# A change to a kernel

A Trainium2 kernel in raw Bass. Each change is traced through the code before it is run; then its result is given, and at the end why.

## The inputs

From the reference program:

~~~python
kernel_name = 'mk_xattn_ffn_d4_seqx_r8_612d60'
~~~

The reference program's inputs, by name, type and shape:

~~~text
x: float32 [8, 128, 128]
ctx_1024: float32 [8, 128, 128]
L0_xattn_wq_w: float32 [128, 128]
L0_xattn_wq_b: float32 [128]
L0_xattn_wk_w: float32 [128, 128]
L0_xattn_wk_b: float32 [128]
L0_xattn_wv_w: float32 [128, 128]
L0_xattn_wv_b: float32 [128]
L0_xattn_wo_w: float32 [128, 128]
L0_xattn_wo_b: float32 [128]
L0_ffn_Wg: float32 [128, 8]
L0_ffn_gamma: float32 [8, 128]
L0_ffn_beta: float32 [8, 128]
L0_ffn_W1: float32 [8, 128, 512]
L0_ffn_b1: float32 [8, 512]
L0_ffn_W2: float32 [8, 512, 128]
L0_ffn_b2: float32 [8, 128]
L1_xattn_Wk: float32 [128, 128]
L1_xattn_bk: float32 [128]
L1_xattn_Wv: float32 [128, 128]
L1_xattn_bv: float32 [128]
L1_xattn_Wq: float32 [16, 128, 128]
L1_xattn_bq: float32 [16, 128]
L1_xattn_Wo: float32 [2048, 128]
L1_xattn_bo: float32 [128]
L1_xattn_Wg: float32 [128, 512]
L1_xattn_bg: float32 [512]
L1_xattn_Wl: float32 [128, 512]
L1_xattn_bl: float32 [512]
L1_xattn_Wm: float32 [512, 128]
L1_xattn_bm: float32 [128]
L1_xattn_g1: float32 [128]
L1_xattn_b1: float32 [128]
L1_xattn_g2: float32 [128]
L1_xattn_b2: float32 [128]
L1_ffn_Wg: float32 [128, 16]
L1_ffn_bg: float32 [16]
L1_ffn_bias: float32 [16]
L1_ffn_W1: float32 [16, 128, 256]
L1_ffn_b1: float32 [16, 256]
L1_ffn_W2: float32 [16, 256, 128]
L1_ffn_b2: float32 [16, 128]
L2_xattn_Wq: float32 [128, 128]
L2_xattn_bq: float32 [128]
L2_xattn_Wk: float32 [128, 128]
L2_xattn_bk: float32 [128]
L2_xattn_Wv: float32 [128, 128]
L2_xattn_bv: float32 [128]
L2_xattn_Wo: float32 [128, 128]
L2_xattn_bo: float32 [128]
L2_ffn_router_w: float32 [8, 128]
L2_ffn_w_gate: float32 [8, 128, 512]
L2_ffn_w_up: float32 [8, 128, 512]
L2_ffn_w_down: float32 [8, 512, 128]
L3_xattn_w_sim: float32 [384]
L3_xattn_b_sim: float32 [1]
L3_xattn_W_qv: float32 [512, 128]
L3_xattn_b_qv: float32 [128]
L3_ffn_router_w: float32 [8, 128]
L3_ffn_router_b: float32 [8]
L3_ffn_w1: float32 [8, 128, 512]
L3_ffn_b1: float32 [8, 512]
L3_ffn_w2: float32 [8, 512, 128]
L3_ffn_b2: float32 [8, 128]
L3_ffn_gamma: float32 [128]
L3_ffn_beta: float32 [128]
~~~

## The kernel

This version passes the check below. Parts that the changes do not touch are left out, as marked.

~~~python
import concourse.bass as bass
from concourse import mybir
from contextlib import ExitStack
NB, P, D = 8, 128, 128
T = NB * P
H = 16
DH = D // H
E0, F0 = 8, 512
E1, F1 = 16, 256
E2, F2 = 8, 512
F3 = 512
FM = 512
# ... lines 13 to 15 left out
COLS, ROWS, SQS = {}, {}, {}
def _place(table, names):
    at = 0
# ... lines 19 to 31 left out
    for step in range(groups):
# ... lines 33 to 38 left out
    for stage, n, back in stages(order, groups, True, False):
# ... lines 40 to 46 left out
    for stage, n, back in stages(order, groups, False, True):
# ... lines 48 to 51 left out
        self.eng, self.sem, self.n = eng, sem, 0
    def one(self):
        self.n += 1
        return 1
# ... lines 56 to 60 left out
def build(nc, x_in, ctx_in, ctxT_in, cols_in, rows_in, sq_in, w0_in, w1q_in, w1o_in, w1m_in, w1_in,
# ... lines 62 to 69 left out
    with ctx:
        def sb(name, shape, dt=F32):
            return ctx.enter_context(nc.sbuf_tensor(name, shape, dt))
        def sem(name):
            return ctx.enter_context(nc.semaphore(name))
# ... lines 75 to 89 left out
        h_hi = sb("hidden_hi", [P, 8, 512], F32R)
        h_lo = sb("hidden_lo", [P, 8, 512], F32R)
        scratch = sb("scratch", [P, 10, 512])
        hT_all = sb("hidden", [P, 2, 4, 512])
# ... lines 94 to 111 left out
        w_in = sb("weights_in", [P, 1024])
        w_hi = sb("weights_in_hi", [P, 2, 1024], F32R)
# ... lines 114 to 117 left out
        cw_wide = scratch[:, 0:4, :].rearrange("p (s a) t -> p s (a t)", s=2)
        h_full = hT_all[:, :, :, :].rearrange("p a c t -> p (a c) t")
        h_hi32 = h_hi[:, :, :].bitcast(F32)
# ... lines 121 to 171 left out
        def col(name, i=0, n=1):
            at = COLS[name][0] + i
            return cols[:, bass.ds(at, n)] if not isinstance(at, int) else cols[:, at:at + n]
# ... lines 175 to 183 left out
        bank = [banks[i // 2][:, i % 2, :] for i in range(8)]
# ... lines 185 to 197 left out
        w_in_loaded = sem("w_in_loaded")
# ... lines 199 to 265 left out
        input_hi_ready = sem("input_hi_ready")
        w_in_ready = [sem("w_in_ready0"), sem("w_in_ready1")]
        w_in_free = [sem("w_in_free0"), sem("w_in_free1")]
        w_out_free = [sem("w_out_free0"), sem("w_out_free1")]
        y_done = sem("y_done")
        y_free = sem("y_free")
# ... lines 272 to 277 stand in the diff
        lo_ready_pool = sem("lo_ready_pool")
        outputs_done = sem("outputs_done")
        outputs_read = sem("outputs_read")
        w2_rounded = sem("w2_rounded")
        w2_split = sem("w2_split")
        cw_turned = sem("cw_turned")
        cw_rows_ready = sem("cw_rows_ready")
        cw_stored = sem("cw_stored")
        cw_wide_loaded = [sem("cw_wide_loaded0"), sem("cw_wide_loaded1")]
# ... lines 287 to 318 left out
        class FFN:
            def __init__(self, experts, width, gated, first, bias, up_bias):
                self.E, self.FC, self.gated = experts, width // P, gated
                self.first, self.bias, self.up_bias = first, bias, up_bias
            def w1(self, part, sub, fc):
                return part[:, sub, fc * P:(fc + 1) * P]
            def up(self, part, sub, fc):
                at = self.FC * P + fc * P
                return part[:, sub, at:at + P]
            def w2(self, sub, fc):
                return w_out[:, sub, fc * D:(fc + 1) * D]
            def in_columns(self):
                return (2 if self.gated else 1) * self.FC * P
            def columns(self):
                return self.in_columns() + self.FC * D
            def hidden_bank(self, n, k):
                return k % 3 if self.gated else (self.FC * n + k) % 4
# ... lines 336 to 338 left out
                return 6 + n % 2 if self.gated else 4 + n
        ffn0 = FFN(E0, F0, False, ACT.Relu, "b1_0", None)
        mlp1 = FFN(1, FM, True, ACT.Relu, "bg1", "bl1")
        class Experts(FFN):
            def __init__(self, experts, width, gated, first, bias, before, cw_rows):
                super().__init__(experts, width, gated, first, bias, None)
# ... lines 345 to 383 stand in the diff
                return self.at["read"] + step + 1
            def split_count(self, e):
                return self.at["w2"] + e - 1
            def wide_count(self, e):
                return 16 * (self.at["wide"] + e // 2)
        cw_rows1 = nc.dram_tensor("cw_rows1", [E1, T], F32).ap()
        cw_rows2 = nc.dram_tensor("cw_rows2", [E2, T], F32).ap()
        ffn1 = Experts(E1, F1, False, ACT.Relu, "b1_1", None, cw_rows1)
        ffn2 = Experts(E2, F2, True, ACT.Silu, None, ffn1, cw_rows2)
        ffn3 = FFN(1, F3, False, ACT.Relu, "b1_3", None)
        def halves(eng, order, f, close, between={}, before_last=None, after_first=None):
            groups, iterations = (2, 1) if f.E == 1 else (4, f.E // 2)
            last = order[-1][0]
            for stage, n, back in stages(order, groups, True, False):
# ... lines 398 to 403 left out
            if iterations > 1:
                with eng.Fori(1, iterations) as i:
                    for stage, n, back in stages(order, groups, True, True):
# ... lines 407 to 414 left out
        def _(sp):
            sp.dma_start(x[:, :, :], x_in).then_inc(x_loaded, 16)
            sp.dma_start(ctxT[:, :], ctxT_in).then_inc(ctx_loaded, 16)
            first = SQS["wk1"][0]
            sp.dma_start(sq[:, 0:first], sq_in[:, 0:first]).then_inc(sq_loaded, 16)
            sp.dma_start(cols[:, :], cols_in).then_inc(cols_loaded, 16)
            sp.dma_start(rows[:, :], rows_in.broadcast_to([P, ROWS["end"]])).then_inc(rows_loaded, 16)
            sp.dma_start(sq[:, first:SQS["end"]], sq_in[:, first:SQS["end"]]).then_inc(sq_rest_loaded, 16)
            sp.dma_start(b2_0[:, :], b2_0_in).then_inc(b2_loaded, 16)
            sp.dma_start(b2_1[:, :], b2_1_in).then_inc(b2_loaded, 16)
            sp.sem_inc(w_loaded_free, 1)
            for sub in range(2):
                sp.sem_inc(w_out_free[sub], 1)
            def load_weights(source, f, sub):
                cut, end = f.in_columns(), f.columns()
                sp.wait_ge(w_loaded_free, 1)
                sp.sem_inc(w_loaded_free, -1)
                sp.dma_start(w_in[:, 0:cut], source[:, 0:cut]).then_inc(w_in_loaded, 16)
                sp.wait_ge(w_out_free[sub], 1)
                sp.sem_inc(w_out_free[sub], -1)
                sp.dma_start(w_out[:, sub, 0:end - cut], source[:, cut:end]).then_inc(w_out_loaded[sub], 16)
            def load_experts(source, f):
                with sp.Fori(0, f.E // 2) as i:
                    for sub in range(2):
                        load_weights(source[bass.ds(2 * i + sub, 1), :, :]
                                     .rearrange("e p n -> p (e n)"), f, sub)
            def load_mixed(source, f):
                cut, end = f.in_columns(), f.columns()
                def load_first(e):
                    sp.wait_ge(w_loaded_free, 1)
                    sp.sem_inc(w_loaded_free, -1)
                    sp.dma_start(w_in[:, 0:cut], source[e, :, 0:cut]).then_inc(w_in_loaded, 16)
                def load_second(e):
                    if e < 2:
                        sp.wait_ge(w_out_free[e], 1)
                        sp.sem_inc(w_out_free[e], -1)
                    elif e < 4:
                        sp.wait_ge(outputs_done, f.outputs_count(2 * e - 3))
                    else:
                        sp.wait_ge(w2_split, f.split_count(e - 2))
                    sp.dma_start(w_out[:, e % 2, 0:end - cut], source[e, :, cut:end])\
# ... lines 456 to 462 stand in the diff
                    load_first(e)
                    load_second(e)
                load_first(2)
                load_first(3)
                load_second(2)
                sp.wait_ge(cw_rows_ready, f.at["turned"] + 2)
                sp.dma_start(f.cw_rows, cwT[0:f.E, :]).then_inc(cw_stored, 16)
                sp.wait_ge(cw_stored, 16)
                sp.sem_inc(cw_stored, -16)
# ... lines 472 to 474 left out
                for e in range(4, f.E):
# ... lines 476 to 479 left out
            sp.dma_start(wq1[:, :, :], w1q_in).then_inc(w1_attn_loaded, 16)
            sp.dma_start(wo1[:, :, :], w1o_in).then_inc(w1_attn_loaded, 16)
            load_weights(w1m_in, mlp1, 0)
            load_mixed(w1_in, ffn1)
            sp.dma_start(ctx_tok[:, :, :], ctx_in).then_inc(ctx_tok_loaded, 16)
            load_mixed(w2_in, ffn2)
            load_weights(w3_in, ffn3, 0)
            for half in range(2):
                sp.wait_ge(result_ready, 1)
                sp.sem_inc(result_ready, -1)
                four = slice(4 * half, 4 * half + 4)
                sp.dma_start(out[:, four, :], x[:, four, :]).then_inc(store_done, 16)
            sp.wait_ge(store_done, 32)
        @block.gpsimd
        def _(pool):
# ... lines 495 to 532 left out
            def narrow_attention(prune):
                pool.wait_ge(qkv_ready_pool, 1)
                pool.sem_inc(qkv_ready_pool, -1)
                def spread_queries_keys(it, n):
# ... lines 537 to 550 left out
                    pool.tensor_tensor(q_b_lo[:, at, :], qT[:, tok], q_b_hi[:, at, :],
                                       ALU.subtract).then_inc(st.sem, st.one())
# ... lines 553 to 598 left out
            def split_weights(f, sub):
                n = slice(0, f.in_columns())
                pool.wait_ge(w_in_loaded, 16)
                pool.sem_inc(w_in_loaded, -16)
                pool.wait_ge(w_in_free[sub], 1)
                pool.sem_inc(w_in_free[sub], -1)
                pool.tensor_scalar(w_hi[:, sub, n], w_in[:, n], 1.0, None, ALU.mult)\
                    .then_inc(st.sem, st.one())
                pool.wait_ge(st.sem, st.n)
                pool.tensor_tensor(w_lo[:, sub, n], w_in[:, n], w_hi[:, sub, n], ALU.subtract)\
                    .then_inc(st.sem, st.one())
                pool.wait_ge(st.sem, st.n)
                pool.sem_inc(w_in_ready[sub], 1)
                pool.sem_inc(w_loaded_free, 1)
                st.close()
# ... lines 614 to 625 stand in the diff
                    pool.sem_inc(w_in_ready[e % 2], 1)
                    pool.sem_inc(w_loaded_free, 1)
                def split_second(e):
                    n = slice(0, f.FC * D)
                    pool.wait_ge(w2_rounded, f.split_count(e))
                    pool.tensor_tensor(w2_lo[:, e % 2, n], w_out[:, e % 2, n], w2_hi[:, e % 2, n], ALU.subtract)\
                        .then_inc(w2_split, 1)
# ... lines 633 to 656 stand in the diff
                pool.sem_inc(rows_wanted, -1)
                pool.tensor_tensor(mv[:, :, :], xm[:, :, :], row_b("bm1"), ALU.add).then_inc(rows_added, 1)
                pool.tensor_tensor(x[:, :, :], x[:, :, :], row_b("be2"), ALU.add).then_inc(rows_added, 1)
            def split_other_experts(f):
                split_weights(f, 1)
                with pool.Fori(1, f.E // 2):
                    for sub in range(2):
                        split_weights(f, sub)
            def wide_attention():
                def self_products(it, n):
# ... lines 667 to 669 left out
                    pool.tensor_tensor(qmk[:, n % 2, :, :], qh[:, n % 2, :, :],
                                       qT[:, tok][:, None, :].broadcast_to([P, 4, P]), ALU.mult)\
                        .then_inc(qmk_ready, 1)
                def self_values(it, n):
                    pool.wait_ge(self_w_ready, 1)
                    pool.sem_inc(self_w_ready, -1)
                    pool.tensor_tensor(mva[:, n % 2, :, :],
                                       mv[:, bass.ds(2 * it + n // 4, 1), :].broadcast_to([P, 4, D]),
                                       self_w[:, n % 2, :, None].broadcast_to([P, 4, D]), ALU.mult)\
# ... lines 679 to 707 left out
        def _(act):
            st = Steps(act, act_steps)
            def evacuate_transposed(dst, also=(), split=False, at=0):
                for half in range(2):
                    act.wait_ge(transposed, 1)
                    act.sem_inc(transposed, -1)
                    tokens = slice(half * 512, (half + 1) * 512)
                    act.activation(dst[:, tokens], bank[at + half][:, :], ACT.Copy).then_inc(st.sem, st.one())
# ... lines 716 to 725 left out
            def enter_halves(f):
                def take(half):
                    act.wait_ge(transposed, 1)
                    act.sem_inc(transposed, -1)
                    tokens = slice(half * 512, (half + 1) * 512)
                    source = bank[f.output_bank(half)][:, :]
                    act.activation(in_hi[:, 0, tokens], source, ACT.Copy).then_inc(st.sem, st.one())
                    act.activation(xnT[:, tokens], source, ACT.Copy).then_inc(st.sem, st.one())
# ... lines 734 to 738 left out
            def narrow_attention(prune):
                def exps(it, n):
                    act.wait_ge(neg_max_ready, 1)
                    act.sem_inc(neg_max_ready, -1)
                    for i in range(8):
                        h = 8 * (n % 2) + i
                        act.activation(prob[:, n // 2 % 2, h, :], b8(n % 3)[:, i, :], ACT.Exp,
                                       bias=neg_max8[:, n % 4, i:i + 1],
# ... lines 747 to 765 left out
            def wide_attention():
# ... lines 767 to 771 left out
                def copy_headsT(it, n):
                    act.wait_ge(headsT_done, 1)
                    act.sem_inc(headsT_done, -1)
                    act.activation(headsT[:, n % 2, :, :], b4(5), ACT.Copy).then_inc(headsT_ready, 1)
# ... lines 776 to 794 left out
            def ffn(f, enter=True):
                tokens_in = enter_halves(f) if enter else None
                def hidden(i, n):
                    half, e = n % 2, 2 * i + n // 2
                    for fc in range(f.FC):
# ... lines 800 to 803 left out
                        kw = {"bias": col(f.bias, e * f.FC + fc)} if f.bias else {}
                        act.activation(hT[:, half, fc, :], bank[f.hidden_bank(n, fc)][:, :], f.first, **kw)\
# ... lines 806 to 808 left out
                order = [(hidden, range(4), 0)]
                halves(act, order, f, st.close, {2: router_exp} if f.E > 1 else {})
            def mixed(f):
                tokens_in = enter_halves(f)
                def first_layer(s, fc):
                    e, j = s // 2, f.slot(s, fc)
                    if s >= f.ring:
                        act.wait_ge(outputs_done, f.outputs_count(s - f.ring))
                    act.wait_ge(hidden_done, f.hidden_count(s, fc))
                    kw = {"bias": col(f.bias, e * f.FC + fc)} if f.bias else {}
                    act.activation(h_full[:, j, :], bank[f.hidden_bank(s, fc)][:, :], f.first, **kw)\
                        .then_inc(first_ready, 1)
# ... lines 821 to 829 stand in the diff
                    act.sem_inc(w_out_loaded[e % 2], -16)
                    if e >= 4:
                        act.wait_ge(outputs_done, f.outputs_count(2 * e - 3))
                    act.activation(w2_hi[:, e % 2, n], w_out[:, e % 2, n], ACT.Copy).then_inc(w2_rounded, 1)
                def copy_weights():
                    for half in range(2):
                        act.wait_ge(cw_turned, f.at["turned"] + half + 1)
                        act.activation(cwT[0:f.E, half * 512:(half + 1) * 512],
                                       bank[f.turned[half]][0:f.E, :], ACT.Copy).then_inc(cw_rows_ready, 1)
                for s in range(f.plain):
                    if s == 2:
                        router_exp()
                    for fc in range(f.FC):
# ... lines 843 to 866 stand in the diff
                    act.wait_ge(outputs_done, f.outputs_count(f.steps - 2 + half))
                    act.activation(y_feat[:, 4 * half:4 * half + 4, :], b4(f.sums[half]), ACT.Copy)\
                        .then_inc(sums_ready, 1)
            act.wait_ge(cols_loaded, 16)
            evacuate_transposed(xnT)
# ... lines 872 to 883 left out
            for g in range(2):
                act.wait_ge(x3_neg, 1)
                act.sem_inc(x3_neg, -1)
                for i in range(4):
                    b = 4 * g + i
                    act.activation(prob[:, 0, b, :], b4(g)[:, i, :], ACT.Exp,
                                   bias=neg_max[:, g, i:i + 1], accum_out=z[:, 0, b:b + 1])\
# ... lines 891 to 901 left out
        def _(pe):
# ... lines 903 to 922 left out
            def split_products(o, left, right, start, stop):
                mm(o, left(LOW), right(HIGH), start=start, stop=False)
                mm(o, left(HIGH), right(LOW), start=False, stop=False)
                return mm(o, left(HIGH), right(HIGH), start=False, stop=stop)
# ... lines 927 to 1103 left out
            def ffn(f, b2=None, source=None, router=None):
                def hidden(i, n):
                    first = isinstance(i, int) and i == 0
# ... lines 1107 to 1119 left out
                    tokens = slice(half * 512, (half + 1) * 512)
                    for fc in range(f.FC):
# ... lines 1122 to 1127 left out
                        at_bank = f.hidden_bank(n, fc)
# ... lines 1129 to 1137 left out
                def output(i, n):
# ... lines 1139 to 1146 left out
                    for t in range(4):
                        tokens = slice(t * P, (t + 1) * P)
# ... lines 1149 to 1155 left out
                def routing():
# ... lines 1157 to 1159 left out
                    if router is not None:
                        route(router, f.E, xnT)
                halves(pe, [(hidden, range(4), 0), (output, range(4), 1)], f, lambda: None, {0: routing},
                       (lambda: bias_products(b2, f.E)) if b2 else None,
                       (lambda: turn_weights(f.E)) if b2 else None)
                pe.wait_ge(y_free, y_banks)
                pe.sem_inc(y_free, -y_banks)
            def mixed(f, b2, source, router):
                def hidden(s):
                    sub, half = s // 2 % 2, s % 2
                    if s == 0:
                        transpose_half(0, source, f.output_bank(0))
                    if s == 1 and f.FC == 2:
                        transpose_half(1, source, f.output_bank(1))
                    if half == 0:
                        pe.wait_ge(w_in_ready[sub], 1)
                        pe.sem_inc(w_in_ready[sub], -1)
                    if s < 2:
                        pe.wait_ge(input_ready, 1)
                        pe.sem_inc(input_ready, -1)
                    tokens = slice(half * 512, (half + 1) * 512)
# ... lines 1181 to 1200 stand in the diff
                        m.then_inc(hidden_done, 1)
                def routing():
                    pe.wait_ge(feat_ready, 2)
                    pe.sem_inc(feat_ready, -2)
                    route(router, f.E, xnT, f.logits)
                def turn_weights():
# ... lines 1207 to 1210 left out
                    for half in range(2):
                        if f.gated and half == 1:
                            pe.wait_ge(outputs_read, f.read_count(0))
                        for i in range(4):
                            t = pe.transpose(b4(f.turned[half])[0:f.E, i, :], cw[:, 4 * half + i, 0:f.E],
                                             ident[:, :])
                        t.then_inc(cw_turned, 1)
                def plain_output(s):
# ... lines 1219 to 1222 left out
                    if f.gated:
                        pe.wait_ge(gated_ready, f.gated_count(s, f.FC - 1))
                        if s in (1, 2):
                            pe.wait_ge(cw_rows_ready, f.at["turned"] + s)
                        if s == 3:
                            pe.wait_ge(outputs_read, f.read_count(1))
                    else:
                        pe.wait_ge(first_ready, f.first_count(s, f.FC - 1))
                        if s >= 2:
                            pe.wait_ge(outputs_read, f.read_count(s - 2))
                    for t in range(4):
                        for fc in range(f.FC):
                            m = mm(b4(f.plain_banks[s])[:, t, :], h_full[:, f.slot(s, fc), t * P:(t + 1) * P],
                                   f.w2(sub, fc), start=(fc == 0), stop=(fc == f.FC - 1))
                    m.then_inc(outputs_done, 1)
                def output(s):
                    e, half = s // 2, s % 2
                    o, opening, last = bank[f.sums[half]][:, :], s < f.plain + 2, s >= f.steps - 2
                    if half == 0:
                        pe.wait_ge(w2_split, f.split_count(e))
                    if opening:
                        pe.wait_ge(cw_rows_ready, f.at["turned"] + 2)
                        if f.gated:
                            pe.wait_ge(outputs_read, f.read_count(2 + half))
                    if opening and b2:
# ... lines 1248 to 1266 stand in the diff
                for s in range(f.steps + f.lag):
                    if s < f.steps:
                        hidden(s)
                    if s == 1:
                        routing()
                    if s == 2 and f.gated:
                        turn_weights()
                    if f.lag <= s < f.lag + f.plain:
                        plain_output(s - f.lag)
                    elif s >= f.lag + f.plain:
                        output(s - f.lag)
                    if s == f.plain - 1 and not f.gated:
                        turn_weights()
                for half in range(2):
                    pe.wait_ge(sums_ready, f.at["sums"] + half + 1)
# ... lines 1282 to 1383 left out
        def _(dve):
# ... lines 1385 to 1399 left out
            def norm_apply(half, src, dst, give=None, gamma=None, shift=None, meanwhile=None):
# ... lines 1401 to 1411 left out
                for b in batches:
                    if gamma:
                        dve.scalar_tensor_tensor(dst[:, b, :], src[:, b, :], rstd[:, b:b + 1], shift(b),
                                                 ALU.mult, ALU.add).then_inc(st.sem, st.one())
                    else:
                        dve.tensor_scalar(dst[:, b, :], src[:, b, :], mean_var[:, b, 0:1], rstd[:, b:b + 1],
                                          ALU.subtract, ALU.mult).then_inc(st.sem, st.one())
# ... lines 1419 to 1431 left out
            def add_row_to_x(name):
                dve.tensor_tensor(x[:, :, :], x[:, :, :], row_b(name), ALU.add).then_inc(st.sem, st.one())
# ... lines 1434 to 1436 left out
            def copy_projected(dst, at, bias, scale):
                for half in range(2):
                    dve.wait_ge(projected, 1)
                    dve.sem_inc(projected, -1)
                    dve.tensor_scalar(dst[:, half * 512:(half + 1) * 512], bank[at + half][:, :],
                                      col(bias), scale, ALU.add, ALU.mult).then_inc(st.sem, st.one())
# ... lines 1443 to 1455 left out
            def narrow_attention(prune):
# ... lines 1457 to 1481 left out
                def scale_out(it, n):
# ... lines 1483 to 1488 left out
                    dve.tensor_tensor(attT[:, n // 2 * P:n // 2 * P + P], out_copy[:, at, :],
                                      bank[7][:, 256:256 + P], ALU.mult).then_inc(st.sem, st.one())
# ... lines 1491 to 1509 left out
                def rank(it, n):
                    dve.wait_ge(ranked_done, 1)
                    dve.sem_inc(ranked_done, -1)
                    dve.tensor_scalar(ranked[:, 0:P], bank[7][0:2 * H, P - 1::-1][:, 0:P], -1.0, None,
                                      ALU.mult).then_inc(st.sem, st.one())
# ... lines 1515 to 1533 left out
                def keep_values(it, n):
# ... lines 1535 to 1538 left out
                    dve.tensor_tensor(v_kept[:, :, :, :].rearrange("p b h c -> p (b h) c"),
                                      v_wide[:, :, :, :].rearrange("p b h c -> p (b h) c"),
                                      bank[7][:, 0:2 * H][:, :, None].broadcast_to([P, 2 * H, 32]),
                                      ALU.mult).then_inc(st.sem, st.one())
# ... lines 1543 to 1558 left out
            def attention_output():
                dve.wait_ge(x_bias_ready, 1)
                dve.sem_inc(x_bias_ready, -1)
                for half in range(2):
# ... lines 1563 to 1565 left out
                    dve.tensor_tensor(part, part, b4(2 + half), ALU.add).then_inc(st.sem, st.one())
# ... lines 1567 to 1569 left out
            def wide_attention():
# ... lines 1571 to 1581 left out
                def maxima(it, n):
# ... lines 1583 to 1590 left out
                    dve.tensor_scalar(neg_max[:, n, :], m, -SC1, None, ALU.mult).then_inc(st.sem, st.one())
                    dve.wait_ge(st.sem, st.n)
                    dve.scalar_tensor_tensor(self_arg[:, n % 2, :], own, SC1, neg_max[:, n, :],
                                             ALU.mult, ALU.add).then_inc(st.sem, st.one())
# ... lines 1595 to 1636 left out
            def route(experts, biases, give=(), at=7):
# ... lines 1638 to 1649 left out
                for b in range(NB):
                    dve.max(best[:, b, :], logits[:, b, 0:experts]).then_inc(st.sem, st.one())
# ... lines 1652 to 1663 left out
                dve.tensor_scalar(w_a[:, :], gap_exp[:, :], 1.0, None, ALU.add).then_inc(st.sem, st.one())
# ... lines 1665 to 1667 left out
                dve.tensor_tensor(w_b[:, :], w_a[:, :], gap_exp[:, :], ALU.mult).then_inc(st.sem, st.one())
                full = [P, NB, experts]
# ... lines 1670 to 1685 left out
            def copy_weights(experts):
                dve.wait_ge(cwT_done, 1)
                dve.sem_inc(cwT_done, -1)
                for half in range(2):
                    dve.tensor_copy(cwT[0:experts, half * 512:(half + 1) * 512],
                                    bank[4 + half][0:experts, :]).then_inc(st.sem, st.one())
# ... lines 1692 to 1694 left out
            def add_biases():
                dve.wait_ge(bias_done, 1)
                dve.sem_inc(bias_done, -1)
                for half in range(2):
                    part = x[:, 4 * half:4 * half + 4, :]
                    dve.tensor_tensor(part, part, b4(4 + half), ALU.add).then_inc(st.sem, st.one())
                dve.wait_ge(st.sem, st.n)
                dve.sem_inc(y_free, 2)
            def split_input(half):
                tokens = slice(half * 512, (half + 1) * 512)
                dve.wait_ge(input_hi_ready, 1)
                dve.sem_inc(input_hi_ready, -1)
                dve.tensor_tensor(in_lo[:, 0, tokens], xnT[:, tokens], in_hi[:, 0, tokens],
                                  ALU.subtract).then_inc(input_ready, 1)
            def scaled_input(e, sub):
                for half in range(2):
                    tokens = slice(half * 512, (half + 1) * 512)
                    for part in (in_hi, normed):
                        dve.tensor_scalar(part[:, sub, tokens], kT[:, tokens], col("gamma0", e),
                                          col("beta0", e), ALU.mult, ALU.add).then_inc(st.sem, st.one())
                    dve.wait_ge(st.sem, st.n)
                    dve.tensor_tensor(in_lo[:, sub, tokens], normed[:, sub, tokens],
                                      in_hi[:, sub, tokens], ALU.subtract).then_inc(input_ready, 1)
            def ffn(f, finish, between={}, before_last=None):
                def gate(i, n):
                    half = n % 2
                    for fc in range(f.FC):
# ... lines 1722 to 1725 left out
                        h, up = hT[:, half, fc, :], bank[3 + f.hidden_bank(n, fc)][:, :]
# ... lines 1727 to 1729 left out
                        else:
                            dve.tensor_tensor(h, up, h, ALU.mult).then_inc(h_ready, 1)
# ... lines 1732 to 1741 left out
                order = [(output, range(4), 1)]
                if f is ffn0:
                    order.insert(0, (next_input, (0, 2), 0))
                if f.gated:
                    order.insert(0, (gate, range(4), 0))
                st.close()
                halves(dve, order, f, st.close, between, before_last)
            def combine(e, n, ps):
                for t in range(4):
                    b = 4 * (n % 2) + t
                    dve.scalar_tensor_tensor(x[:, b, :], ps[:, t, :], cw[:, b, bass.ds(e, 1)],
# ... lines 1753 to 1787 stand in the diff
                    dve.wait_ge(st.sem, st.n)
# ... lines 1789 to 1809 stand in the diff
                        plain_output(s - f.lag)
            def add_sums(half):
                f_half = slice(4 * half, 4 * half + 4)
                dve.wait_ge(sums_turned, 1)
                dve.sem_inc(sums_turned, -1)
                dve.tensor_tensor(x[:, f_half, :], x[:, f_half, :], b4(half), ALU.add)\
                    .then_inc(st.sem, st.one())
                dve.wait_ge(st.sem, st.n)
            def residual_into(dst):
                def finish(e, n, ps):
                    part = dst[:, 4 * n:4 * n + 4, :]
                    dve.tensor_tensor(part, part, ps, ALU.add).then_inc(st.sem, st.one())
# ... lines 1822 to 1847 left out
            def weights0():
                route(E0, [], give=[cw_ready])
                dve.tensor_tensor(cw_sum[:, :], w_a[:, :], w_b[:, :], ALU.add).then_inc(st.sem, st.one())
                dve.wait_ge(st.sem, st.n)
                for b in range(NB):
                    dve.scalar_tensor_tensor(x[:, b, :], xn[:, b, :], cw_sum[:, b:b + 1], x[:, b, :],
                                             ALU.mult, ALU.add).then_inc(st.sem, st.one())
# ... lines 1855 to 1870 left out
            dve.tensor_tensor(xn[:, :, :], xn[:, :, :], row_b("bo1"), ALU.add).then_inc(st.sem, st.one())
# ... lines 1872 to 1908 left out
            def add_features(banks):
                dve.wait_ge(st.sem, st.n)
                for half in range(2):
# ... lines 1912 to 1914 left out
                    dve.tensor_tensor(part, part, b4(banks + half), ALU.add).then_inc(st.sem, st.one())
# ... lines 1916 to 1988 left out
            dve.tensor_tensor(normed[:, 0, :], xnT[:, :], kT[:, :], ALU.mult).then_inc(st.sem, st.one())
# ... lines 1990 to 2001 left out
            dve.tensor_tensor(mv[:, :, :], xn[:, :, :], row_b("b2_3"), ALU.add).then_inc(st.sem, st.one())
# ... lines 2003 to 2060 left out
~~~

## The check

Each version is built for the chip and then run in the instruction-level simulator with its race detector on. The run must end, and the outputs must be finite and agree with the reference within bounds. A version can fail by a data race, a semaphore race, a deadlock, NaN or inf, wrong values, a read of memory that it has not written, or a refusal by the build. The simulator fills memory that was never written with NaN and refuses most reads of bytes that still belong to an earlier tile.

## Change 1, to the kernel above

~~~diff
--- before.py
+++ after.py
@@ -272,6 +272,9 @@
         hidden_done = sem("hidden_done")
         first_ready = sem("first_ready")
         gated_ready = sem("gated_ready")
+        scaled_ready = sem("scaled_ready")
+        full_ready = sem("full_ready")
+        w1_rounded = sem("w1_rounded")
         weighted_ready = sem("weighted_ready")
         hi_ready = sem("hi_ready")
         lo_ready = sem("lo_ready")
@@ -345,39 +348,46 @@
                 self.cw_rows = cw_rows
                 self.steps, self.plain = 2 * experts, 4
                 self.lag, self.ring = (1, 2) if gated else (2, 4)
-                self.slots = 3 if gated else 4
                 self.logits, self.turned, self.sums = (6, (6, 7), (7, 6)) if gated else (4, (7, 4), (7, 4))
                 self.plain_banks = (7, 6, 7, 6) if gated else (5, 6, 5, 6)
                 new = self.steps - self.plain
-                self.totals = {"hidden": self.steps * self.FC,
-                               "first": self.steps * self.FC if gated else self.plain * self.FC + new,
-                               "gated": self.steps * self.FC if gated else 0, "weighted": new * self.FC,
-                               "hi": new * self.FC, "lo": new, "lo_pool": 3 * new if gated else new,
-                               "outputs": self.steps, "read": self.plain, "w2": experts - 2, "turned": 2,
-                               "sums": 2, "wide": experts // 2 - 1}
+                self.totals = {"hidden": self.steps * self.FC * (2 if gated else 1),
+                               "first": (self.steps if gated else self.plain) * self.FC,
+                               "gated": self.plain * self.FC if gated else 0,
+                               "scaled": new * self.FC if gated else 0, "weighted": new * self.FC,
+                               "hi": new * self.FC, "full": 0 if gated else new,
+                               "lo": new * (4 if gated else 1), "lo_pool": 0 if gated else new,
+                               "outputs": self.steps, "read": self.plain, "w1": experts - 2,
+                               "w2": experts - 2, "turned": 2, "sums": 2, "wide": experts // 2 - 1}
                 self.at = {k: before.at[k] + before.totals[k] if before else 0 for k in self.totals}
             def hidden_bank(self, step, fc):
-                return (step * self.FC + fc) % self.slots
+                k = step * self.FC + fc
+                return k % 2 if self.gated else k % 4
+            def up_bank(self, step, fc):
+                return 2 + fc
             def slot(self, step, fc):
                 return step % self.ring * self.FC + fc
-            def hidden_count(self, step, fc):
-                return self.at["hidden"] + step * self.FC + fc + 1
+            def hidden_count(self, step, fc, up=False):
+                k = step * self.FC + fc
+                return self.at["hidden"] + (2 * k + (2 if up else 1) if self.gated else k + 1)
             def first_count(self, step, fc):
-                if self.gated or step < self.plain:
-                    return self.at["first"] + step * self.FC + fc + 1
-                return self.at["first"] + self.plain * self.FC + step - self.plain + 1
+                return self.at["first"] + step * self.FC + fc + 1
             def gated_count(self, step, fc):
                 return self.at["gated"] + step * self.FC + fc + 1
+            def scaled_count(self, step, fc):
+                return self.at["scaled"] + (step - self.plain) * self.FC + fc + 1
             def weighted_count(self, step, fc):
-                back = fc if self.gated else 1 - fc
-                return self.at["weighted"] + (step - self.plain) * self.FC + back + 1
+                return self.at["weighted"] + (step - self.plain) * self.FC + fc + 1
             def hi_count(self, step, fc):
-                return self.weighted_count(step, fc) - self.at["weighted"] + self.at["hi"]
-            def lo_count(self, step):
-                return self.at["lo"] + step - self.plain + 1
-            def lo_pool_count(self, step, fc):
-                per = 3 if self.gated else 1
-                return self.at["lo_pool"] + per * (step - self.plain) + fc + 1
+                return self.at["hi"] + (step - self.plain) * self.FC + fc + 1
+            def full_count(self, step):
+                return self.at["full"] + step - self.plain + 1
+            def lo_count(self, step, fc):
+                return self.at["lo"] + ((step - self.plain) * 4 + fc + 1 if self.gated else step - self.plain + 1)
+            def lo_pool_count(self, step):
+                return self.at["lo_pool"] + step - self.plain + 1
+            def round_count(self, e):
+                return self.at["w1"] + e - 1
             def outputs_count(self, step):
                 return self.at["outputs"] + step + 1
             def read_count(self, step):
@@ -456,7 +466,10 @@
                         .then_inc(w_out_loaded[e % 2], 16)
                 def load_wide(e):
                     if e >= 4:
-                        sp.wait_ge(weighted_ready, f.weighted_count(2 * e - 3, f.FC - 1 if f.gated else 0))
+                        if f.gated:
+                            sp.wait_ge(scaled_ready, f.scaled_count(2 * e - 3, f.FC - 1))
+                        else:
+                            sp.wait_ge(weighted_ready, f.weighted_count(2 * e - 3, f.FC - 1))
                     sp.dma_start(cw_wide[:, e % 2, :], f.cw_rows[e:e + 1, :].broadcast_to([P, T]))\
                         .then_inc(cw_wide_loaded[e % 2], 16)
                 for e in range(2):
@@ -614,12 +627,7 @@
             def mixed(f):
                 def split_first(e):
                     n = slice(0, f.in_columns())
-                    pool.wait_ge(w_in_loaded, 16)
-                    pool.sem_inc(w_in_loaded, -16)
-                    pool.wait_ge(hidden_done, f.hidden_count(2 * e - 3, f.FC - 1))
-                    pool.tensor_scalar(w_hi[:, e % 2, n], w_in[:, n], 1.0, None, ALU.mult)\
-                        .then_inc(st.sem, st.one())
-                    pool.wait_ge(st.sem, st.n)
+                    pool.wait_ge(w1_rounded, f.round_count(e))
                     pool.tensor_tensor(w_lo[:, e % 2, n], w_in[:, n], w_hi[:, e % 2, n], ALU.subtract)\
                         .then_inc(st.sem, st.one())
                     pool.wait_ge(st.sem, st.n)
@@ -633,24 +641,33 @@
                     if e >= f.E - 2:
                         pool.wait_ge(w2_split, f.split_count(e))
                         pool.sem_inc(w_out_free[e % 2], 1)
-                def low_part(s, fc):
-                    j = f.slot(s, fc)
-                    pool.wait_ge(hi_ready, f.hi_count(s, fc))
+                def low_part(s):
+                    j = f.slot(s, 0)
+                    pool.wait_ge(hi_ready, f.hi_count(s, 0))
+                    pool.wait_ge(full_ready, f.full_count(s))
                     pool.tensor_tensor(h_lo[:, j, :], h_full[:, j, :], h_hi32[:, j, :], ALU.subtract)\
                         .then_inc(lo_ready_pool, 1)
+                def scale(s, fc):
+                    e, half, h = s // 2, s % 2, h_full[:, f.slot(s, fc), :]
+                    pool.wait_ge(cw_wide_loaded[e % 2], f.wide_count(e))
+                    pool.wait_ge(first_ready, f.first_count(s, fc))
+                    pool.tensor_tensor(h, h, cw_wide[:, e % 2, half * 512:(half + 1) * 512], ALU.mult)\
+                        .then_inc(scaled_ready, 1)
                 split_weights(f, 1)
                 split_first(2)
                 split_first(3)
                 split_second(2)
-                first_at, second_at = (1, 0) if f.gated else (0, 1)
                 for s in range(f.plain, f.steps):
                     e = s // 2
-                    for fc in range(3 if f.gated else 1):
-                        low_part(s, fc)
-                    if s % 2 == first_at and e + 2 < f.E:
+                    if f.gated:
+                        for fc in range(4):
+                            scale(s, fc)
+                    else:
+                        low_part(s)
+                    if s % 2 == 0 and e >= 3:
+                        split_second(e)
+                    if s % 2 == 1 and e + 2 < f.E:
                         split_first(e + 2)
-                    if s % 2 == second_at and e + 1 < f.E:
-                        split_second(e + 1)
                 st.close()
             def mlp_rows():
                 pool.wait_ge(rows_wanted, 1)
@@ -821,9 +838,21 @@
                 def high_part(s, fc):
                     j = f.slot(s, fc)
                     act.wait_ge(weighted_ready, f.weighted_count(s, fc))
-                    relu = not f.gated and fc == 1
-                    act.activation(h_hi[:, j, :], h_full[:, j, :], ACT.Relu if relu else ACT.Copy)\
-                        .then_inc(hi_ready, 1)
+                    if f.gated:
+                        act.activation(h_hi[:, j, :], bank[f.up_bank(s, fc)][:, :], ACT.Copy).then_inc(hi_ready, 1)
+                    elif fc == 1:
+                        act.activation(h_hi[:, j, :], bank[f.hidden_bank(s, fc)][:, :], ACT.Relu)\
+                            .then_inc(hi_ready, 1)
+                    else:
+                        act.activation(h_hi[:, j, :], h_full[:, j, :], ACT.Relu).then_inc(hi_ready, 1)
+                        act.wait_ge(hi_ready, f.hi_count(s, fc))
+                        act.activation(h_full[:, j, :], h_full[:, j, :], ACT.Relu).then_inc(full_ready, 1)
+                def round_first(e):
+                    n = slice(0, f.in_columns())
+                    act.wait_ge(w_in_loaded, 16)
+                    act.sem_inc(w_in_loaded, -16)
+                    act.wait_ge(hidden_done, f.hidden_count(2 * e - 3, f.FC - 1, True))
+                    act.activation(w_hi[:, e % 2, n], w_in[:, n], ACT.Copy).then_inc(w1_rounded, 1)
                 def round_second(e):
                     n = slice(0, f.FC * D)
                     act.wait_ge(w_out_loaded[e % 2], 16)
@@ -843,24 +872,31 @@
                         if (s, fc) == f.second_half_at():
                             tokens_in(1)
                         first_layer(s, fc)
+                    if s in (2, 3):
+                        round_first(s)
                     if s == f.plain - 1 - (1 if f.gated else 0):
                         copy_weights()
                 round_second(2)
                 for s in range(f.plain, f.steps):
-                    first_layer(s, 0)
                     if f.gated:
+                        first_layer(s, 0)
+                        first_layer(s, 1)
+                        high_part(s, 0)
+                        first_layer(s, 2)
+                        high_part(s, 1)
+                        first_layer(s, 3)
+                        high_part(s, 2)
+                        high_part(s, 3)
+                    else:
                         if s > f.plain:
-                            high_part(s - 1, 3)
-                        for fc in range(1, 4):
-                            first_layer(s, fc)
-                            high_part(s, fc - 1)
-                    else:
-                        high_part(s, 1)
+                            high_part(s - 1, 1)
                         high_part(s, 0)
-                    if s % 2 == (0 if f.gated else 1) and s // 2 + 1 < f.E:
-                        round_second(s // 2 + 1)
-                if f.gated:
-                    high_part(f.steps - 1, 3)
+                    if s % 2 == 0 and s // 2 >= 3:
+                        round_second(s // 2)
+                    if s % 2 == 1 and s // 2 + 2 < f.E:
+                        round_first(s // 2 + 2)
+                if not f.gated:
+                    high_part(f.steps - 1, 1)
                 for sub in range(2):
                     act.sem_inc(w_in_free[sub], 1)
                 for half in range(2):
@@ -1181,20 +1217,25 @@
                     for fc in range(f.FC):
                         if s == 0 and f.FC == 4 and fc == 2:
                             transpose_half(1, source, f.output_bank(1))
-                        if s * f.FC + fc >= f.slots:
-                            s_was, fc_was = divmod(s * f.FC + fc - f.slots, f.FC)
-                            if f.gated:
-                                pe.wait_ge(gated_ready, f.gated_count(s_was, fc_was))
-                            elif s_was < f.plain or fc_was == 0:
-                                pe.wait_ge(first_ready, f.first_count(s_was, fc_was))
+                        if f.gated and s * f.FC + fc >= 2:
+                            pe.wait_ge(first_ready, f.first_count(*divmod(s * f.FC + fc - 2, f.FC)))
+                        elif not f.gated and s >= 2:
+                            if s - 2 < f.plain:
+                                pe.wait_ge(first_ready, f.first_count(s - 2, fc))
+                            elif fc == 0:
+                                pe.wait_ge(weighted_ready, f.weighted_count(s - 2, fc))
                             else:
-                                pe.wait_ge(weighted_ready, f.weighted_count(s_was, fc_was))
-                        at_bank = f.hidden_bank(s, fc)
-                        m = split_products(bank[at_bank][:, :],
+                                pe.wait_ge(lo_ready, f.lo_count(s - 2, fc))
+                        m = split_products(bank[f.hidden_bank(s, fc)][:, :],
                                            lambda part: f.w1((w_lo, w_hi)[part], sub, fc),
                                            lambda part: (in_lo, in_hi)[part][:, 0, tokens], True, True)
                         if f.gated:
-                            m = split_products(bank[3 + at_bank][:, :],
+                            m.then_inc(hidden_done, 1)
+                            if 0 < s <= f.plain:
+                                pe.wait_ge(gated_ready, f.gated_count(s - 1, fc))
+                            elif s > f.plain:
+                                pe.wait_ge(lo_ready, f.lo_count(s - 1, fc))
+                            m = split_products(bank[f.up_bank(s, fc)][:, :],
                                                lambda part: f.up((w_lo, w_hi)[part], sub, fc),
                                                lambda part: (in_lo, in_hi)[part][:, 0, tokens],
                                                True, True)
@@ -1248,19 +1289,19 @@
                         pe.wait_ge(b2_loaded, 32)
                         mm(o, b2[0:f.E, :], cwT[0:f.E, half * 512:(half + 1) * 512], start=True, stop=False)
                         opening = False
-                    order = range(4) if f.gated else (1, 0)
-                    for fc in order:
+                    for fc in range(f.FC):
                         w2 = slice(fc * D, (fc + 1) * D)
                         pe.wait_ge(hi_ready, f.hi_count(s, fc))
                         mm(o, w2_lo[:, e % 2, w2], h_hi[:, f.slot(s, fc), :], start=opening, stop=False)
                         opening = False
                         mm(o, w2_hi[:, e % 2, w2], h_hi[:, f.slot(s, fc), :], start=False, stop=False)
+                    order = range(4) if f.gated else (1, 0)
                     for fc in order:
                         w2 = slice(fc * D, (fc + 1) * D)
-                        if fc == f.FC - 1:
-                            pe.wait_ge(lo_ready, f.lo_count(s))
+                        if f.gated or fc == 1:
+                            pe.wait_ge(lo_ready, f.lo_count(s, fc))
                         else:
-                            pe.wait_ge(lo_ready_pool, f.lo_pool_count(s, fc))
+                            pe.wait_ge(lo_ready_pool, f.lo_pool_count(s))
                         m = mm(o, w2_hi[:, e % 2, w2], h_lo[:, f.slot(s, fc), :], start=False,
                                stop=(last and fc == order[-1]))
                     m.then_inc(outputs_done, 1)
@@ -1753,35 +1794,34 @@
                                              x[:, b, :], ALU.mult, ALU.add).then_inc(st.sem, st.one())
             def mixed(f, biases):
                 def gate(s, fc):
+                    dve.wait_ge(hidden_done, f.hidden_count(s, fc, True))
                     dve.wait_ge(first_ready, f.first_count(s, fc))
                     h = h_full[:, f.slot(s, fc), :]
-                    dve.tensor_tensor(h, bank[3 + f.hidden_bank(s, fc)][:, :], h, ALU.mult)\
-                        .then_inc(gated_ready, 1)
+                    dve.tensor_tensor(h, bank[f.up_bank(s, fc)][:, :], h, ALU.mult).then_inc(gated_ready, 1)
                 def weigh(s, fc):
-                    e, half = s // 2, s % 2
-                    h, tokens = h_full[:, f.slot(s, fc), :], slice(half * 512, (half + 1) * 512)
-                    cw_e = cw_wide[:, e % 2, tokens]
-                    dve.wait_ge(cw_wide_loaded[e % 2], f.wide_count(e))
+                    e, half, h = s // 2, s % 2, h_full[:, f.slot(s, fc), :]
                     if f.gated:
-                        dve.wait_ge(gated_ready, f.gated_count(s, fc))
-                        dve.tensor_tensor(h, h, cw_e, ALU.mult).then_inc(weighted_ready, 1)
-                    elif fc == 0:
-                        dve.wait_ge(first_ready, f.first_count(s, fc))
-                        dve.tensor_tensor(h, h, cw_e, ALU.mult).then_inc(weighted_ready, 1)
+                        up = bank[f.up_bank(s, fc)][:, :]
+                        dve.wait_ge(hidden_done, f.hidden_count(s, fc, True))
+                        dve.wait_ge(scaled_ready, f.scaled_count(s, fc))
+                        dve.tensor_tensor(up, up, h, ALU.mult).then_inc(weighted_ready, 1)
                     else:
+                        source = bank[f.hidden_bank(s, fc)][:, :]
+                        dve.wait_ge(cw_wide_loaded[e % 2], f.wide_count(e))
                         dve.wait_ge(outputs_done, f.outputs_count(s - f.ring))
                         dve.wait_ge(hidden_done, f.hidden_count(s, fc))
-                        dve.scalar_tensor_tensor(h, bank[f.hidden_bank(s, fc)][:, :], col(f.bias, e * f.FC + fc),
-                                                 cw_e, ALU.add, ALU.mult).then_inc(weighted_ready, 1)
+                        dve.scalar_tensor_tensor(h if fc == 0 else source, source, col(f.bias, e * f.FC + fc),
+                                                 cw_wide[:, e % 2, half * 512:(half + 1) * 512],
+                                                 ALU.add, ALU.mult).then_inc(weighted_ready, 1)
                 def low_part(s, fc):
                     j = f.slot(s, fc)
                     dve.wait_ge(hi_ready, f.hi_count(s, fc))
                     if f.gated:
-                        dve.tensor_tensor(h_lo[:, j, :], h_full[:, j, :], h_hi32[:, j, :], ALU.subtract)\
-                            .then_inc(lo_ready, 1)
+                        dve.tensor_tensor(h_lo[:, j, :], bank[f.up_bank(s, fc)][:, :], h_hi32[:, j, :],
+                                          ALU.subtract).then_inc(lo_ready, 1)
                     else:
-                        dve.scalar_tensor_tensor(h_lo[:, j, :], h_full[:, j, :], 0.0, h_hi32[:, j, :],
-                                                 ALU.max, ALU.subtract).then_inc(lo_ready, 1)
+                        dve.scalar_tensor_tensor(h_lo[:, j, :], bank[f.hidden_bank(s, fc)][:, :], 0.0,
+                                                 h_hi32[:, j, :], ALU.max, ALU.subtract).then_inc(lo_ready, 1)
                 def plain_output(s):
                     dve.wait_ge(outputs_done, f.outputs_count(s))
                     combine(s // 2, s, b4(f.plain_banks[s]))
@@ -1789,21 +1829,27 @@
                     dve.sem_inc(outputs_read, 1)
                 st.close()
                 for s in range(f.steps + 1):
-                    if f.gated and s < f.steps:
+                    if f.gated and s < f.plain:
                         for fc in range(4):
                             if (s, fc) == (0, 2):
                                 split_input(1)
                             gate(s, fc)
-                            if s > f.plain and fc == 0:
-                                low_part(s - 1, 3)
-                            if s >= f.plain:
-                                weigh(s, fc)
-                    elif f.gated:
-                        low_part(s - 1, 3)
+                    elif f.gated and s < f.steps:
+                        weigh(s, 0)
+                        weigh(s, 1)
+                        low_part(s, 0)
+                        weigh(s, 2)
+                        low_part(s, 1)
+                        weigh(s, 3)
+                        low_part(s, 2)
+                        low_part(s, 3)
                     elif f.plain <= s < f.steps:
+                        weigh(s, 0)
+                        if s > f.plain:
+                            low_part(s - 1, 1)
                         weigh(s, 1)
-                        weigh(s, 0)
-                        low_part(s, 1)
+                    elif s == f.steps and not f.gated:
+                        low_part(s - 1, 1)
                     if s == (1 if f.gated else 2):
                         route(f.E, biases, [cw_ready], f.logits)
                     if f.lag <= s < f.lag + f.plain:
~~~

### Trace

1. The hunks, in order.
- Semaphores `scaled_ready`, `full_ready`, `w1_rounded` are added.
- `Experts`: `slots` goes. Gated gate banks are `k % 2` and up banks `2 + fc`; plain gate banks are `k % 4`. Totals and counts are rewritten.
- SP: the `load_wide` wait becomes `scaled_ready` for the gated FFN.
- Pool: the rounding of `w_hi` leaves; `low_part` shrinks; `scale` (h times `cw_wide`) is added; `split_second` moves.
- Act: `round_first` is added, `high_part` reads PSUM, and the loop is reordered.
- PE: new bank-release waits, two `hidden_done` increments per gated chunk, and a new hi/lo order in `output`.
- DVE: `weigh` writes in place in PSUM, `low_part` reads PSUM, and the loop is reordered.

2. Do the totals equal the real increments? ffn1 has E=16, FC=2, steps=32, new=28.
- `hidden` 64. `first` is 4*2=8, since Act's later loop no longer calls `first_layer`.
- `weighted` is 28*2=56 and `hi` 56: Act does (4,0), then (4,1),(5,0), and so on, with (31,1) after the loop.
- `full` 28, `lo` 28 (the last at DVE s=32), `lo_pool` 28.
- `w1`: e=2,3, then odd s=5..27 gives e=4..15, so 14 = 16-2. `w2`: e=2, then even s=6..30 gives e=3..15, so 14.

ffn2 has E=8, FC=4, new=12: `hidden` 128, `first` 64, `gated` 16, `scaled`, `weighted`, `hi` and `lo` 48 each, `w1` and `w2` 6. Every total matches its code, so offsets through `before` are right.

3. `w_in_loaded` now has two consumers, Pool in `split_weights` and Act in `round_first`. Could Act consume load 0 or 1? Act reaches `round_first(2)` only after `first_layer(2, fc)`, which needs `hidden(2)`, which needs `w_in_ready[1]`. Pool raises that after its own `pool.sem_inc(w_in_loaded, -16)` for expert 1. Load 3 waits on `w_loaded_free`, raised by Pool after `w1_rounded`, which follows Act's decrement. At the end, the next layer's first load follows `split_first(15)` the same way. One outstanding value, one waiter.

4. `w_hi` writes moved from Pool to Act. The old readers are PE for e-2 and Pool's own subtract for e-2. Act keeps `act.wait_ge(hidden_done, f.hidden_count(2 * e - 3, f.FC - 1, True))`; for gated that is 2k+2, the up product. Pool's old subtract ended before `w_in_ready`, so before those matmuls. Pool's `w_lo` write and `w_in` read inherit the DMA and PE order through `w1_rounded`. SBUF to SBUF Copy with a rounding output is legal on Act, as `w2_hi` is written.

5. ffn1 banks: s even uses 0,1 and s odd uses 2,3. `hidden(6)` fc 0 waits `weighted_count(4,0)`: DVE has read bank 0 into `h`. For fc 1, DVE writes `source` in place, Act reads it after `weighted_ready`, DVE reads it after `hi_ready`, and PE's fc 1 waits `lo_count(4,1)`=1. Each engine pair on bank 1 has a wait. `hidden(4)` and `hidden(5)` wait `first_ready` of steps 2 and 3. Each DVE instruction has one PSUM tensor input, and the output is fp32, within the Trainium skill's PSUM rules.

6. ffn1 fc 0 is updated in place: Act makes `h_hi` from `h_full`, waits its own `hi_ready`, then rewrites `h_full` with Relu and raises `full_ready`. Might Pool subtract an unclamped value? `pool.wait_ge(full_ready, f.full_count(s))` stands before it. Slot reuse at s+4 waits `outputs_done` of s, which needs `lo_ready_pool`. Relu after weighting preserves the value only if routing weights are nonnegative; the old fc 1 path already applied Relu to weighted values.

7. Does ffn1 run round without a cycle? PE order is hidden(s), output(s-2). hidden(s) needs lo(s-2,1), made at DVE step s-1 after weigh(s-1,0), which needs hidden(s-1) and outputs(s-5), both earlier on PE. Act gives high(s-2,1) at its step s-1 before high(s-1,0). For e=4: load_first(4) follows split_first(3); round_first(4) is at Act s=5 and needs hidden(5); hidden(8) needs it later. `round_second(4)` at s=8 needs outputs(5), issued at PE loop 7, and output(8) comes at loop 10. `load_wide(4)` waits weighted(5,1). Whichever order the left-out SP lines use, load_first(5), needed at Act s=7, waits at most for weighted(5,1) and w2_split(2), both earlier. No cycle.

8. ffn2 start. PE: gate(0,0) to bank 0, up to bank 2; then 1 and 3; transpose to bank 7; gate(0,2) to bank 0 after first(0,0). Act can supply first(0,0) from `hidden_count`=1 alone. DVE `gate` waits for up count 2 as well. PE's up at s=1 waits `gated_count(0, fc)`. The prior occupants of bank 2 lie in omitted lines; the bank set 0 to 5 is unchanged, so nothing printed shows a conflict.

9. Act in ffn2 at s=2: router_exp, first(2,0..3), `round_first(2)`, `copy_weights`. Does the new wait block `cw_rows_ready`, which plain_output(1) needs? It needs load 2, released by Pool's `split_weights(f, 1)`, and hidden(1), already done. At s=3, `round_first(3)` needs load 3, released by `split_first(2)`, and hidden(3), whose up waits gated(2,3). first(3) needs outputs(1), issued after hidden(2). These all resolve.

10. Steady gated step s=4: PE up(4,0) waits gated(3,0). Act first(4,0), first(4,1); Pool scales each; DVE weigh(4,0) waits up and `scaled_ready`, and multiplies bank 2 in place. Act high(4,0) then reads bank 2, DVE low(4,0) follows `hi_ready`, and PE's up(5,0) waits lo=1. Could gate(4,2) stall Act's high(4,0)? Act puts high(4,0) after first(4,1) only, and PE has issued up(4,0) and gate(4,1) without needing it. first(4,3) needs gate(4,3), which needs first(4,1). DVE gives weigh 0, 1 before low 0. For s=5, first(5,0) waits outputs(3), issued after hidden(4). Last trip s=15: Act ends with high(15,3), DVE low(15,3), then PE output(15).

11. `h_full` in the gated ring of 2: Act's write for s waits outputs(s-2), which follows hi, hence weighted, hence DVE's read and Pool's scale. `h_hi` and `h_lo` inherit that order. `cw_wide` is read by Pool now; `load_wide(e)` waits scaled(2e-3,3), covering e-2's last read, and later DVE work follows `scaled_ready`. Step 14's `cw_wide` value is present because scale(2e,0) waits `wide_count(e)`.

12. `output` opens with the bias product or the first hi product and stops at `order[-1]`; the hi loop covers fc 0..FC-1 once and the low loop once. All three split terms remain. `w2_split(3)` comes after Act s=6; output(6) follows hidden(7) at loop 7, and hidden(7) needs only Act work after `round_second(3)`, which itself needs load_second(3), released by outputs(3). That line closes the last dependency.

13. The counts, bank waits and engine orders all close. The riskiest new access is the in-place product in the up bank shared by DVE, Act and PE, closed by `pe.wait_ge(lo_ready, f.lo_count(s - 1, fc))`. Residual doubt lies in the omitted prior users of banks 2 and 3. The forecast is a pass.

Verdict before the run: it passes the check (chance of passing: 85 in 100).

### Result

The version passed the check.

## Why change 1 passed

A near version failed with a semaphore race:

~~~text
SemaphoreRace: Activation (I-2137) waits for semaphore $109 w_in_loaded >= 16 but is not ordered after Pool (I-750) (decremented it to 0), which can make it false again after SP (I-118) (incremented it to 16) met it: on hardware the wait may pass before that, after it, or never.
~~~

From that version to this one:

~~~diff
--- before.py
+++ after.py
@@ -873,6 +873,6 @@
                             tokens_in(1)
                         first_layer(s, fc)
-                    if s in (1, 2):
-                        round_first(s + 1)
+                    if s in (2, 3):
+                        round_first(s)
                     if s == f.plain - 1 - (1 if f.gated else 0):
                         copy_weights()
~~~

It could most easily have broken at `w_in_loaded`, which two engines now consume: Pool in `split_weights` and Act in `round_first` with `act.wait_ge(w_in_loaded, 16)`. SP refills it to 16 for each expert, so Act's wait must come after Pool's decrement for expert 1.

The guard `if s in (2, 3):` with `round_first(s)` secures that. `first_layer(2, fc)` waits on `hidden_done` of step 2. PE's `hidden(2)` has `sub = s // 2 % 2` = 1, so it first waits on `w_in_ready[1]`. Pool raises that only after `pool.sem_inc(w_in_loaded, -16)` for expert 1.

The near version used `if s in (1, 2):` with `round_first(s + 1)`. There `round_first(2)` followed `first_layer(1, fc)`, and step 1 still has `sub` 0. `hidden_count(2 * e - 3, ...)` for e = 2 also asks only for step 1. Nothing in that chain follows Pool's consumption of expert 1's load, so Act could be satisfied by the wrong 16. The message says so: Activation I-2137 "is not ordered after Pool (I-750) (decremented it to 0)". I-750 is likely the decrement in `split_weights(f, 1)`. The rule is the checker's, read from the message: a wait must be ordered against a decrement that can undo what met it.

On a chip. No chip run of this version is shown, and a pass in the simulator leaves that open.

The trace in hindsight. The forecast was right, and step 3 decided it: it asked whether Act could take load 0 or 1 and closed that through `hidden(2)` and `w_in_ready[1]`.

Steps 8 and 10 give ffn2 counts without ffn1's offset. "`hidden_count`=1" and "up count 2" are 65 and 66, since ffn1 contributes 64. "lo=1" is 29, after ffn1's 28.

Step 12's "hidden(7) needs only Act work after `round_second(3)`" is false. Its gate products also need first(6,2) and first(6,3), and its up products need step 6's low parts. Act's share of those precedes `round_second(3)`, and no cycle arises.

Step 7's "waits at most for weighted(5,1) and w2_split(2)" is false: `load_first(5)` itself waits on `w_loaded_free`, which Pool raises in `split_first(4)`, after Act's `round_first(4)` at s=5. That is earlier than Act s=7 too, so no cycle arises.

Step 7 leaned on left-out SP lines and step 8 on unprinted earlier users of banks 2 and 3. The pass settles both for the checker.

To carry over. When a change gives a decremented semaphore a second consumer on another engine, check that each consumer's wait is ordered after the other's earlier decrement, following the per-expert semaphore index that the chain actually waits on.
